# A change to a kernel

A Trainium2 kernel in raw Bass. Each change is traced through the code before it is run; then its result is given, and at the end why.

## The inputs

From the reference program:

~~~python
kernel_name = 'mk_xattn_seq_d2_seqx_r4_15ef7e'
~~~

The reference program's inputs, by name, type and shape:

~~~text
x: float32 [2, 512, 512]
ctx_2048: float32 [2, 1024, 512]
mask_Bx1xSxS2_ff0: float32 [2, 1, 512, 1024]
L0_xattn_Wq: float32 [512, 512]
L0_xattn_bq: float32 [512]
L0_xattn_Wk: float32 [512, 128]
L0_xattn_bk: float32 [128]
L0_xattn_Wv: float32 [512, 128]
L0_xattn_bv: float32 [128]
L0_xattn_Wo: float32 [512, 512]
L0_xattn_bo: float32 [512]
L0_xattn_gamma: float32 [512]
L0_xattn_beta: float32 [512]
L1_xattn_ln1_scale: float32 [512]
L1_xattn_ln1_offset: float32 [512]
L1_xattn_wq1: float32 [512, 2048]
L1_xattn_bq1: float32 [2048]
L1_xattn_wk1: float32 [512, 2048]
L1_xattn_bk1: float32 [2048]
L1_xattn_wv1: float32 [512, 2048]
L1_xattn_bv1: float32 [2048]
L1_xattn_wo1: float32 [2048, 512]
L1_xattn_bo1: float32 [512]
L1_xattn_bias_k1: float32 [1, 1, 16, 128]
L1_xattn_bias_v1: float32 [1, 1, 16, 128]
L1_xattn_ln2_scale: float32 [512]
L1_xattn_ln2_offset: float32 [512]
L1_xattn_wq2: float32 [512, 2048]
L1_xattn_bq2: float32 [2048]
L1_xattn_wk2: float32 [512, 2048]
L1_xattn_bk2: float32 [2048]
L1_xattn_wv2: float32 [512, 2048]
L1_xattn_bv2: float32 [2048]
L1_xattn_wo2: float32 [2048, 512]
L1_xattn_bo2: float32 [512]
L1_xattn_bias_k2: float32 [1, 1, 16, 128]
L1_xattn_bias_v2: float32 [1, 1, 16, 128]
L1_xattn_ln_mlp_scale: float32 [512]
L1_xattn_ln_mlp_offset: float32 [512]
L1_xattn_w_fc1: float32 [512, 2048]
L1_xattn_b_fc1: float32 [2048]
L1_xattn_w_fc2: float32 [2048, 512]
L1_xattn_b_fc2: float32 [512]
~~~

## The kernel

This version passes the check below. Parts that the changes do not touch are left out, as marked.

~~~python
from contextlib import ExitStack
import numpy as np
import concourse.bass as bass
from concourse import mybir
F32 = mybir.dt.float32
F32R = mybir.dt.float32r
BF16 = mybir.dt.bfloat16
F16 = mybir.dt.float16
ALU = mybir.AluOpType
ACT = mybir.ActivationFunctionType
AX = mybir.AxisListType
P = 128
B, L, S, D = 2, 512, 1024, 512
CT, LT, ST = D // P, L // P, S // P
KVH, GROUPS, HD = 8, 4, 16
NH0 = KVH * GROUPS
LAYERS, HEADS, KD = 2, 16, 128
PAIRS = HEADS // 2
F = 2048
FPAIRS = F // 256
SCALE0 = HD ** -0.5
# ... lines 22 to 24 left out
Q_ORDER = (0, 0, 1, 1, 0, 2)
K_ORDER = (0, 1, 0, 1, 2, 0)
STACK = HD * len(Q_ORDER)
VW = 64
STEPS0 = LT * GROUPS
STEPS = 2 * LT
P_Q, P_V = (2, 7, 8, 9), (3, 4, 5, 6)
T_OUT, T_K0, T_K1, T_V, T_START = 0, (4, 5), (6, 7), (8, 9), 10
S_V2, S_Q0, S_Q1, S_EX0, S_EX1, S_V3, U_START = range(7)
# ... lines 34 to 37 left out
L_V, L_OUT1, L_START = (12, 17), (13, 14, 15, 16), 18
E_PV, E_OUT0, E_OUT1 = (0, 1, 4, 7), (2, 3, 5, 6), (8, 9, 10, 11)
U_PROJ0, U_TAIL, U_PAIR, U_LAST, U_MLP = 10, T_START + U_START, 24, L_START + U_START, 2 * FPAIRS
U_LOOP = [U_PROJ0 + U_TAIL + y * ((PAIRS - 1) * U_PAIR + U_LAST) for y in range(LAYERS)]
U_END = [u + (PAIRS - 1) * U_PAIR for u in U_LOOP]
U_B = U_END[-1] + 12 + U_MLP
F_Q0, F_K0, F_Q1, F_K1, F_V = 0, (1, 2), 3, (4, 5), (6, 7, 8, 9)
FS_K0, FS_K1, FS_V, FS_Q0, FS_Q1 = (0, 1), (2, 3), (4, 5, 6, 9), 7, 8
F_PAIR = 10
QK_B = 2 + LAYERS * PAIRS + FPAIRS // 2
V_B = LAYERS * PAIRS
O_B = LAYERS * PAIRS + FPAIRS
TURNS = 2 + LAYERS
TURN_ORDER = (2, 3, 0, 1)
PASSES = ((0, 0), (0, 1), (1, 0))
def build(nc, d):
    with ExitStack() as ctx:
        sems = {}
        def sem(name):
            sems[name] = ctx.enter_context(nc.semaphore(name))
            return sems[name]
        start = (nc.sbuf_base + 31) // 32 * 32
        at = [start]
        def sb(name, shape, dt, n=1):
            size = int(np.prod(shape[1:])) * (2 if dt in (BF16, F16) else 4)
            made = []
            for i in range(n):
                made.append(nc.alloc_sbuf_tensor_at(name if n == 1 else f"{name}{i}", shape, dt, offset=at[0]))
                at[0] += (size + 31) // 32 * 32
            return made[0] if n == 1 else made
        ctxT = sb("ctxT", [P, CT, S], F32R, 2)
        hT = sb("hT", [P, CT, L], F32R, 2)
        x_res = sb("x_res", [P, LT, D], F32)
# ... lines 71 to 73 left out
        stg_o = sb("stg_o", [P, 2, D], F32)
        bv_row = sb("bv_row", [P, 256], F32)
        ident = sb("ident", [P, P], F32)
        zero = sb("zero", [P, 1], F32)
# ... lines 78 to 83 stand in the diff
        mean_var = sb("mean_var", [P, LT, 2], F32)
        lnv = sb("lnv", [P, 5, LT], F32)
        region = at[0]
        q_stack = sb("q_stack", [STACK, NH0, L], BF16)
# ... lines 88 to 97 left out
        w0q = sb("w0q", [P, CT, D], F32R, 2)
        w0kv = sb("w0kv", [P, CT, 256], F32R, 2)
        assert at[0] <= end0
        at[0] = inputs_at = end0
        w0o = sb("w0o", [P, CT, D], F32R, 2)
        parts_at = at[0]
        a0 = sb("a0", [P, LT, D], F32)
        nm0 = sb("nm0", [P, 2], F32)
# ... lines 106 to 111 stand in the diff
        at[0] = inputs_at
        st_ctx = sb("st_ctx", [P, CT, S], F32)
        st_x = sb("st_x", [P, CT, L], F32)
        st_kv = sb("st_kv", [P, CT, 256], F32)
        ends.append(at[0])
        at[0] = region
        wa = sb("wa", [P, 3, CT, 256], F32R, 2)
        wo = sb("wo", [P, 2, D], F32R, 2)
        proj = sb("proj", [P, 512], F32, 2)
        projected_at = at[0]
        kT = [sb(f"kT{h}_", [P, S], F32R, 2) for h in range(2)]
# ... lines 123 to 145 left out
        gT = [[sb(f"gT{k}{i}_", [P, L], F32R, 2) for i in range(2)] for k in range(2)]
        assert at[0] <= turned_at
        assert max(ends) <= nc.sbuf_usable_end, (max(ends), nc.sbuf_usable_end)
        ps_s = [ctx.enter_context(nc.psum_tensor(f"ps_s{i}", [P, S], F32)) for i in range(2)]
        ps_t = [ctx.enter_context(nc.psum_tensor(f"ps_t{i}", [P, 512], F32)) for i in range(2)]
        ps_m = [ctx.enter_context(nc.psum_tensor(f"ps_m{i}", [P, 512], F32)) for i in range(2)]
# ... lines 152 to 164 stand in the diff
        bank_filled = sem("bank_filled")
        bank_free = sem("bank_free")
        part_done = sem("part_done")
        v3_done = sem("v3_done")
        s0_filled, max0_done, exp0_done = sem("s0_filled"), sem("max0_done"), sem("exp0_done")
        t0_filled, t0_hi, t0_lo = sem("t0_filled"), sem("t0_hi"), sem("t0_lo")
        t1_copied, t1_hi, t1_cast, t1_lo = sem("t1_copied"), sem("t1_hi"), sem("t1_cast"), sem("t1_lo")
        pv0_done, pv0_free = sem("pv0_done"), sem("pv0_free")
        a0_done = sem("a0_done")
        row_added = sem("row_added")
        var_done, sqrt_done, ln_done = sem("var_done"), sem("sqrt_done"), sem("ln_done")
        turn_filled, h_done, h_hi, h_lo = sem("turn_filled"), sem("h_done"), sem("h_hi"), sem("h_lo")
        col_done = sem("col_done")
        proj_hi, proj_lo = sem("proj_hi"), sem("proj_lo")
        s_filled, raw_done, nm_done, exp_done = sem("s_filled"), sem("raw_done"), sem("nm_done"), sem("exp_done")
# ... lines 180 to 187 left out
        def f32(t):
            return t.bitcast(F32)
# ... lines 190 to 198 left out
        def _(sp):
            for dst, name in ((cols, "cols"), (cols0, "cols0"), (colf, "colf"), (lnc, "lnc"), (bv0, "bv0")):
                src = d[name]
                sp.dma_start(dst[:], src.partition_broadcast(P) if name == "bv0" else src).then_inc(const_in, 16)
            def apart():
                sp.sem_inc(apart_sp, 1)
            def load_row(k, i):
                sp.wait_ge(row_added, k + 1)
                sp.dma_start(row[:], d["rows"][i, :].partition_broadcast(P)).then_inc(row_in, 16)
            def load_qk(use, src):
                sp.wait_ge(qk_lo, 2 * use + 2)
                sp.dma_start(stg_qk[:], src).then_inc(qk_in, 16)
            def load_v(use, src):
                sp.wait_ge(v_lo, use + 1)
                sp.dma_start(stg_v[:], src).then_inc(v_in, 16)
            def load_o(use, src):
                sp.wait_ge(o_lo, use + 1)
                sp.dma_start(stg_o[:], src).then_inc(o_in, 16)
# ... lines 217 to 227 stand in the diff
                sp.dma_start(x_res[:], d["x"][b, :, :, :]).then_inc(xres_in, 16)
                load_row(b * TURNS, 0)
                sp.dma_start(stg_o[:], d["rows0"].partition_broadcast(P)).then_inc(rows0_in, 16)
                load_qk(b * QK_B + 1, d["w0o"])
                for i in range(6):
                    sp.wait_ge(part_done, b * 6 + i + 1)
                    scr = scr_k[i, :, :, :] if i < 2 else scr_q[i - 2, :, :, :]
                    sp.dma_start(scr, parts[i % 2][:]).then_inc(scr_out, 16)
                    sp.wait_ge(scr_out, 16 * (b * 6 + i + 1))
                    apart()
                    for j in range(len(Q_ORDER)):
                        part = (K_ORDER if i < 2 else Q_ORDER)[j]
# ... lines 240 to 249 left out
                for y in range(LAYERS):
                    pair_loads(y * PAIRS)
                    load_row(b * TURNS + 1 + y, y + 1)
                    if y == 0:
                        sp.wait_ge(row_added, b * TURNS + 3)
                        apart()
                    with sp.Fori(0, PAIRS - 1) as pr:
                        f = y * PAIRS + pr
                        load_o(b * O_B + f, d["wo"][f, :, :, :])
                        pair_loads(f + 1)
                    f = y * PAIRS + PAIRS - 1
# ... lines 261 to 280 stand in the diff
        @block.gpsimd
        def _(pool):
            nc.gpsimd.memset(zero[:], 0.0).then_inc(zero_made, 1)
            pool.wait_ge(zero_made, 1)
# ... lines 285 to 288 left out
            pool.sem_inc(proj_lo, 2)
            pool.sem_inc(qk_lo, 2)
            pool.sem_inc(v_lo, 1)
            pool.sem_inc(o_lo, 1)
            pool.sem_inc(row_added, 1)
            def lo(out, x, hi):
                return nc.gpsimd.tensor_tensor(out, x, f32(hi), ALU.subtract)
# ... lines 296 to 303 left out
            def lo_o(use):
                pool.wait_ge(o_hi, use + 1)
                lo(wo[1][:], stg_o[:], wo[0][:]).then_inc(o_lo, 1)
            def lo_w0(use, w):
                pool.wait_ge(qk_hi, 2 * use + 2)
                flat = [t[:].rearrange("p (s c) n -> p s (c n)", s=2) for t in w]
                lo(flat[1], stg_qk[:], flat[0]).then_inc(qk_lo, 2)
            def add_row(k):
                pool.wait_ge(row_in, 16 * (k + 1))
                nc.gpsimd.tensor_tensor(x_res[:], x_res[:], row[:].unsqueeze(1).to_broadcast([P, LT, D]),
                                        ALU.add).then_inc(row_added, 1)
            def lo_turn(k):
                for i in range(2):
                    pool.wait_ge(h_hi, CT * k + i + 1)
                    c = TURN_ORDER[i]
                    lo(hT[1][:, c, :], h_fea[:, c, :], hT[0][:, c, :]).then_inc(h_lo, 1)
# ... lines 320 to 325 stand in the diff
                lo_w0(b * QK_B + 1, w0o)
                with pool.Fori(0, KVH * STEPS0 // 2) as pr:
                    for i in range(2):
                        t = b * KVH * STEPS0 + 2 * pr + i
                        pool.wait_ge(t1_copied, t + 2)
                        nc.gpsimd.tensor_tensor(p16[i][0][:, 6:8, :], p32[i][:, 2:4, :],
                                                zero[:].unsqueeze(2).to_broadcast([P, 2, P]), ALU.add).then_inc(t1_cast, 1)
# ... lines 333 to 423 left out
        def _(act):
# ... lines 425 to 432 left out
            def split_v(use):
                act.wait_ge(v_in, 16 * (use + 1))
                copy(wa[0][:, 2].rearrange("p c n -> p (c n)"), stg_v[:]).then_inc(v_hi, 1)
            def split_o(use):
                act.wait_ge(o_in, 16 * (use + 1))
                copy(wo[0][:], stg_o[:]).then_inc(o_hi, 1)
            def root(k):
                act.wait_ge(var_done, k + 1)
                nc.scalar.activation(lnv[:, 1, :], lnv[:, 0, :], ACT.Sqrt).then_inc(sqrt_done, 1)
            def turn_hi(k):
                for i, c in enumerate(TURN_ORDER):
                    act.wait_ge(h_done, CT * k + i + 1)
                    copy(hT[0][:, c, :], h_fea[:, c, :]).then_inc(h_hi, 1)
            act.sem_inc(t1_copied, 1)
# ... lines 447 to 461 stand in the diff
                                         scale=-1.0).then_inc(exp0_done, 1)
                def step0(t, ahead):
                    act.wait_ge(pv0_done, t0 + t + 1)
                    act.wait_ge(t0_filled, 2 * (t0 + t) + 1)
                    nc.scalar.activation(p16[t % 2][0][:, 0:4, :], ps_t[t % 2][:].rearrange("p (s n) -> p s n", s=4),
                                         ACT.Copy, scale=P_TOP).then_inc(t0_hi, 1)
                    act.wait_ge(t0_filled, 2 * (t0 + t) + 2)
                    nc.scalar.activation(p32[t % 2][:], ps_t[1 - t % 2][:].rearrange("p (s n) -> p s n", s=4),
                                         ACT.Copy, scale=P_TOP).then_inc(t1_copied, 1)
# ... lines 471 to 485 left out
                for y in range(LAYERS):
# ... lines 487 to 492 left out
                    def exp(t):
                        h, lt, i = t // LT % 2, t % LT, t % STEPS
                        act.wait_ge(nm_done, T + t + 1)
                        nc.scalar.activation(pext[:, i:i + 1], lb[:, h, lt:lt + 1], ACT.Exp,
                                             bias=nm[:, i:i + 1], scale=SCALE1)
                        nc.scalar.activation(p[t % 2][:], ps_s[t % 2][:], ACT.Exp, bias=nm[:, i:i + 1],
                                             scale=SCALE1, accum_out=sums[:, i:i + 1]).then_inc(exp_done, 1)
# ... lines 500 to 515 left out
                    n0 = b * U_B + (U_PROJ0 if y == 0 else U_END[y - 1])
# ... lines 517 to 543 left out
                    with act.Fori(0, PAIRS - 1) as pr:
# ... lines 545 to 547 left out
                        n0 = b * U_B + U_LOOP[y] + pr * U_PAIR
# ... lines 549 to 584 left out
                    n0 = b * U_B + U_END[y]
# ... lines 586 to 610 left out
                def gelu(fp):
                    act.wait_ge(g_lo, (b * FPAIRS + fp) * 2 + 2)
                    for i in range(2):
                        act.wait_ge(bank_filled, b * U_B + U_B - U_MLP + 2 * fp + i + 1)
                        nc.scalar.activation(g[i][:], ps_m[i][:], ACT.Gelu,
                                             bias=colf[:, fp * 2 + i:fp * 2 + i + 1]).then_inc(bank_free, 1)
# ... lines 617 to 620 left out
                for j in range(FPAIRS // 2):
# ... lines 622 to 625 left out
                    act.wait_ge(mlp_out, b * FPAIRS + 2 * j + 1)
                    split_o(b * O_B + V_B + 2 * j + 1)
                    if more:
                        split_qk(b * QK_B + 3 + V_B + j, 1)
                        gelu(2 * j + 2)
                        act.wait_ge(mlp_out, b * FPAIRS + 2 * j + 2)
                        split_o(b * O_B + V_B + 2 * j + 2)
        @block.tensor
        def _(pe):
            def passes(out, lhs, rhs, n_tiles, start=True, stop=True):
                for c in range(n_tiles):
                    for i, (x, y) in enumerate(PASSES):
# ... lines 638 to 643 stand in the diff
                for lt in range(LT):
                    if ready is not None:
                        pe.wait_ge(ln_done, ready + lt + 1)
                    for c in TURN_ORDER:
                        mm = nc.tensor.transpose(turned_bank(c)[:, lt * P:(lt + 1) * P],
                                                 src[:, lt, c * P:(c + 1) * P], ident[:])
                        if lt == LT - 1:
                            mm.then_inc(turn_filled, 1)
            def apart():
                pe.sem_inc(apart_pe, 1)
            pe.wait_ge(const_made, 2)
            pe.sem_inc(pv0_done, 2)
# ... lines 656 to 667 stand in the diff
                    passes(ps_m[P_Q[i] % 2][:], lambda x, c: w0q[x][:, c, i * P:(i + 1) * P],
                           lambda y, c: hT[y][:, c, :], CT).then_inc(bank_filled, 1)
                project_q0(0)
                for i in range(4):
                    free(nb + P_V[i])
                    for s in range(2):
                        st = 2 * i + s
                        mm = passes(ps_m[P_V[i] % 2][:, s * 256:(s + 1) * 256],
                                    lambda x, c: ctxT[x][:, c, st * P:(st + 1) * P],
                                    lambda y, c: w0kv[y][:, c, :], CT)
                    mm.then_inc(bank_filled, 1)
# ... lines 679 to 683 left out
                def scores0(t):
# ... lines 685 to 688 left out
                    for n in range(2):
                        mm = nc.tensor.matmul(ps_s[t % 2][:, n * 512:(n + 1) * 512],
# ... lines 691 to 694 left out
                def turned0(t):
                    pe.wait_ge(exp0_done, t0 + t + 1)
                    for q in range(2):
                        pe.wait_ge((t1_copied, t0_lo)[q], t0 + t + 1)
                        for s in range(4):
                            st = 4 * q + s
                            mm = nc.tensor.transpose(ps_t[(t + q) % 2][:, s * P:(s + 1) * P],
                                                     p0[t % 2][:, st * P:(st + 1) * P], ident[:])
                        mm.then_inc(t0_filled, 1)
                def values0(t):
# ... lines 705 to 708 left out
                    for st in range(ST):
                        if st == ST // 2:
                            pe.wait_ge(t1_lo, t0 + t + 1)
                        for x in range(2):
                            mm = nc.tensor.matmul(ps_m[lt % 2][:, gr * VW:gr * VW + 49], p16[t % 2][x][:, st, :],
# ... lines 714 to 735 left out
                    if t + 3 < STEPS0:
                        scores0(t + 3)
                    values0(t - 1)
                values0(STEPS0 - 1)
# ... lines 740 to 748 stand in the diff
                for y in range(LAYERS):
                    def project(n, slot, h, src, tokens):
                        free(n0 + n)
                        passes(ps_m[n % 2][:], lambda x, c: wa[x][:, slot, c, h * P:(h + 1) * P],
                               lambda q, c: src[q][:, c, tokens], CT).then_inc(bank_filled, 1)
                    def project_k(n, h, i):
                        project(n, 1, h, ctxT, slice(i * 512, (i + 1) * 512))
                    def project_q(n, h):
                        project(n, 0, h, hT, slice(0, L))
                    def project_v(n, i):
                        free(n0 + n)
                        for s in range(2):
                            st = 2 * i + s
                            mm = passes(ps_m[n % 2][:, s * 256:(s + 1) * 256],
# ... lines 763 to 767 left out
                    def extra_logits(n, k, h):
                        free(n0 + n)
                        projected(k)
                        for lt in range(LT):
                            for x in range(2):
                                mm = nc.tensor.matmul(ps_m[n % 2][:, 2 * lt:2 * lt + 2],
# ... lines 774 to 776 left out
                    def scores(t):
                        h, lt = t // LT % 2, t % LT
                        for n in range(2):
                            mm = passes(ps_s[t % 2][:, n * 512:(n + 1) * 512],
# ... lines 781 to 783 left out
                    def turned(t):
                        pe.wait_ge(exp_done, T + t + 1)
                        for q in range(2):
                            pe.wait_ge(t_lo, 2 * (T + t) + q + 1)
                            for s in range(4):
                                st = 4 * q + s
                                mm = nc.tensor.transpose(ps_t[q][:, s * P:(s + 1) * P],
# ... lines 791 to 802 left out
                    def output(ns, h, lts):
                        pe.wait_ge(c_lo, 4 * it + 2 * h + 2)
                        for n, lt in zip(ns, lts):
                            free(n0 + n)
                            passes(ps_m[n % 2][:], lambda x, c: cT[x][:, h, lt * P:(lt + 1) * P],
                                   lambda q, c: wo[q][:, h, :], 1).then_inc(bank_filled, 1)
# ... lines 809 to 811 left out
                    if y == 0:
                        start, vs = T_START, T_V
                        pe.wait_ge(qk_lo, 2 * (b * QK_B + 2) + 4)
                        for i in range(2):
                            project_k(T_K0[i], 0, i)
                        for i in range(2):
                            project_k(T_K1[i], 1, i)
                    else:
                        n0, start, vs = nb + U_END[y - 1], L_START, L_V
                    pe.wait_ge(v_lo, it + 2)
                    for i in range(y, 2):
# ... lines 823 to 830 stand in the diff
                    scores(0)
                    extra_logits(start + S_EX1, FS_Q1, 1)
                    scores(1)
                    project_v(start + S_V3, 3)
# ... lines 835 to 838 left out
                    with pe.Fori(0, PAIRS - 1) as pr:
                        it = b * V_B + f0 + pr
                        f = f0 + pr
                        F0, T = (it + 1) * F_PAIR, it * STEPS
                        n0 = nb + U_LOOP[y] + pr * U_PAIR
# ... lines 844 to 893 left out
                    n0 = nb + U_END[y]
                    more = y + 1 < LAYERS
                    pvs, out0, out1 = (L_PV, L_OUT0, L_OUT1) if more else (E_PV, E_OUT0, E_OUT1)
# ... lines 897 to 918 left out
                    output(out0[1:2], 0, [1])
                    values(pvs[2], 2)
                    output(out0[2:3], 0, [2])
                    if more:
                        project_k(L_K1[1], 1, 1)
                    output(out0[3:4], 0, [3])
                    turned(7)
                    values(pvs[3], 3)
                    if more:
                        pe.wait_ge(v_lo, b * V_B + f0 + PAIRS + 2)
                        project_v(L_V[0], 0)
# ... lines 930 to 943 stand in the diff
                        pe.wait_ge(g_lo, (b * FPAIRS + fp) * 2 + i + 3)
                        for lt in range(LT):
                            mm = passes(ps_s[lt // 2][:, (lt % 2) * 512:(lt % 2 + 1) * 512],
                                        lambda x, c: gT[fp % 2][i][x][:, lt * P:(lt + 1) * P],
                                        lambda q, c: wo[q][:, i, :], 1,
                                        start=fp == 0 and i == 0, stop=fp == FPAIRS - 1 and i == 1)
                    mm.then_inc(mlp_out, 1)
                hidden(0)
                for fp in range(FPAIRS):
                    if fp + 1 < FPAIRS:
                        hidden(fp + 1)
                    product(fp)
        @block.vector
        def _(dve):
            step = [0, 0]
            def link(ins):
                step[1] += 1
                ins.then_inc(dve_step, 1)
# ... lines 962 to 971 stand in the diff
            dve.sem_inc(t0_lo, 1)
            dve.sem_inc(t_lo, 2)
# ... lines 974 to 995 stand in the diff
            def tokens_normal():
                for lt in range(LT):
                    normal(h_tok, lt).then_inc(ln_done, 1)
            def features(k, col):
                def column(i, c):
                    if isinstance(col, int):
                        return lnc[:, col + i * CT + c:col + i * CT + c + 1]
                    return lnc[:, bass.ds(col + i * CT + c, 1)]
                for i, c in enumerate(TURN_ORDER):
                    dve.wait_ge(turn_filled, CT * k + i + 1)
                    nc.vector.tensor_scalar(h_fea[:, c, :], turned_bank(c), column(0, c), column(1, c),
                                            ALU.mult, ALU.add).then_inc(h_done, 1)
                for i in range(2, CT):
                    c = TURN_ORDER[i]
                    dve.wait_ge(h_hi, CT * k + i + 1)
# ... lines 1011 to 1049 stand in the diff
                    link(nc.vector.tensor_copy(dst[1], u))
# ... lines 1051 to 1058 stand in the diff
                    lt, i = t % STEPS0 // GROUPS, t % 2
                    if t >= 2:
                        dve.wait_ge(exp0_done, t0 + t - 1)
                    dve.wait_ge(s0_filled, t0 + t + 1)
                    apart()
                    nc.vector.tensor_tensor_reduce(sm[i][:], ps_s[i][:], mask[:, lt, :], -1.0, 3.0e38,
                                                   ALU.add, ALU.min, nm0[:, i:i + 1]).then_inc(max0_done, 1)
                def lo0(t):
                    dve.wait_ge(t0_hi, t0 + t + 1)
                    part = p16[t % 2]
                    nc.vector.scalar_tensor_tensor(out=part[1][:, 0:4, :],
                                                   in0=ps_t[t % 2][:].rearrange("p (s n) -> p s n", s=4), scalar=P_TOP,
                                                   in1=part[0][:, 0:4, :], op0=ALU.mult, op1=sub).then_inc(t0_lo, 1)
# ... lines 1072 to 1111 left out
                sums0(LT * GROUPS)
                normalised(LT * GROUPS)
                n0 = nb + U_PROJ0
                for i, c in enumerate(TURN_ORDER):
# ... lines 1116 to 1125 stand in the diff
                    def add_column(n, k, kind, h):
                        dve.wait_ge(bank_filled, n0 + n + 1)
                        dve.wait_ge(proj_lo, F0 + k + 1)
                        nc.vector.tensor_scalar(proj[k % 2][:], ps_m[n % 2][:], column(kind, h), None, ALU.add)\
                            .then_inc(bank_free, 1)
                    def add_bv(n, k):
                        dve.wait_ge(bank_filled, n0 + n + 1)
                        dve.wait_ge(proj_lo, F0 + k + 1)
                        nc.vector.tensor_tensor(proj[k % 2][:].rearrange("p (s n) -> p s n", s=2),
                                                ps_m[n % 2][:].rearrange("p (s n) -> p s n", s=2),
                                                bv_row[:].unsqueeze(1).to_broadcast([P, 2, 256]), ALU.add)\
                            .then_inc(bank_free, 1)
# ... lines 1138 to 1157 left out
                    def turned(t):
                        off = (t % 2) * P
                        for q in range(2):
                            dve.wait_ge(t_hi, 2 * (T + t) + q + 1)
                            part = [x[:, 4 * q:4 * q + 4, off:off + P] for x in pT[t // 2 % 2]]
# ... lines 1163 to 1179 left out
                    def output(ns, h, lts):
                        dve.wait_ge(den_done, 4 * it + 2 * h + 2)
                        for n, lt in zip(ns, lts):
                            dve.wait_ge(bank_filled, n0 + n + 1)
                            t = h * LT + lt
                            nc.vector.scalar_tensor_tensor(
                                out=x_res[:, lt, :], in0=ps_m[n % 2][:], scalar=r[:, t:t + 1],
                                in1=x_res[:, lt, :], op0=ALU.mult, op1=ALU.add).then_inc(bank_free, 1)
                    f0 = y * PAIRS
                    it = b * V_B + f0
                    F0, T = it * F_PAIR, it * STEPS
                    at_cols = y * 4 * HEADS
                    if y == 0:
                        start, vs = T_START, T_V
# ... lines 1194 to 1201 stand in the diff
                        for i, (col, op) in enumerate(((mean_var[:, :, 0], sub), (lnv[:, 4, :], ALU.mult))):
                            for lt in range(LT):
                                mm = nc.vector.scalar_tensor_tensor(
                                    out=x_res[:, lt, :], in0=x_res[:, lt, :], scalar=col[:, lt:lt + 1],
# ... lines 1206 to 1218 stand in the diff
                            add_bv(vs[i], FS_V[i])
                    norm(b * TURNS + 1 + y, EPS1, v01)
                    tokens_normal()
                    extra_columns(it)
                    features(b * TURNS + 1 + y, y * 2 * CT)
                    add_bv(start + S_V2, FS_V[2])
                    add_column(start + S_Q0, FS_Q0, 0, 0)
                    add_column(start + S_Q1, FS_Q1, 0, 1)
# ... lines 1227 to 1237 left out
                    with dve.Fori(0, PAIRS - 1) as pr:
                        it = b * V_B + f0 + pr
                        F0, T = (it + 1) * F_PAIR, it * STEPS
                        n0 = nb + U_LOOP[y] + pr * U_PAIR
# ... lines 1242 to 1288 left out
                    n0 = nb + U_END[y]
                    more = y + 1 < LAYERS
                    pvs, out0, out1 = (L_PV, L_OUT0, L_OUT1) if more else (E_PV, E_OUT0, E_OUT1)
                    at_this, at_next = y * 4 * HEADS + (PAIRS - 1) * 2, (y + 1) * 4 * HEADS
                    for t in range(2, STEPS):
# ... lines 1294 to 1309 left out
                        if t == 6:
                            output(out0[2:3], 0, [2])
                        if t in (5, 6) and more:
                            add_column(L_K1[t - 5], FS_K1[t - 5], 1, 1)
                        if t == 6:
                            output(out0[3:4], 0, [3])
                    at_cols = at_this
                    extra_value(pvs[3], 3)
# ... lines 1318 to 1327 stand in the diff
                for fp in range(FPAIRS):
                    for i in range(2):
                        dve.wait_ge(g_hi, (b * FPAIRS + fp) * 2 + i + 1)
                        nc.vector.tensor_tensor(gT[fp % 2][i][1][:], g[i][:], f32(gT[fp % 2][i][0][:]), sub)\
                            .then_inc(g_lo, 1)
                dve.wait_ge(row_added, b * TURNS + 5)
                dve.wait_ge(mlp_out, FPAIRS * (b + 1))
                for lt in range(LT):
                    nc.vector.tensor_tensor(x_res[:, lt, :], ps_s[lt // 2][:, (lt % 2) * 512:(lt % 2 + 1) * 512],
# ... lines 1337 to 1347 stand in the diff
    def tiles(w):
        return w.reshape(-1, P, w.shape[1]).transpose(1, 0, 2)
    def both(name):
        return [i[f"L1_xattn_{name}{y}"] for y in (1, 2)]
    d = {
        "x": x.reshape(B, LT, P, D).transpose(0, 2, 1, 3),
        "xT": x.transpose(0, 2, 1).reshape(B, CT, P, L).transpose(0, 2, 1, 3),
        "ctxT": c.transpose(0, 2, 1).reshape(B, CT, P, S).transpose(0, 2, 1, 3),
        "mask": i["mask_Bx1xSxS2_ff0"].reshape(B, LT, P, S).transpose(0, 2, 1, 3),
        "w0q": tiles(i["L0_xattn_Wq"]).reshape(P, 2, CT * 256),
        "w0o": tiles(i["L0_xattn_Wo"]).reshape(P, 2, CT * 256),
        "w0kv": tiles(np.concatenate([i["L0_xattn_Wk"], i["L0_xattn_Wv"]], axis=1)),
# ... lines 1360 to 1389 left out
~~~

## The check

Each version is built for the chip and then run in the instruction-level simulator with its race detector on. The run must end, and the outputs must be finite and agree with the reference within bounds. A version can fail by a data race, a semaphore race, a deadlock, NaN or inf, wrong values, a read of memory that it has not written, or a refusal by the build. The simulator fills memory that was never written with NaN and refuses most reads of bytes that still belong to an earlier tile.

## Change 1, to the kernel above

~~~diff
--- before.py
+++ after.py
@@ -78,6 +78,7 @@
         cols = sb("cols", [P, LAYERS * 4 * HEADS], F32)
         lnc = sb("lnc", [P, (LAYERS + 1) * 2 * CT], F32)
         cols0 = sb("cols0", [P, 5], F32)
+        cols0q = sb("cols0q", [P, 4], F32)
         colf = sb("colf", [P, F // P], F32)
         bv0 = sb("bv0", [P, P], F32)
         stats = sb("stats", [P, LT, 6], F32)
@@ -106,6 +107,7 @@
         red0 = sb("red0", [P, GROUPS, HD], F32)
         rden0 = sb("rden0", [P, GROUPS], F32)
         tmp0 = sb("tmp0", [P, 512], F32, 2)
+        tmp_lo = sb("tmp_lo", [P, 512], F32)
         ends = [at[0]]
         at[0] = parts_at
         parts = sb("parts", [P, 3, 512], BF16, 2)
@@ -152,13 +154,16 @@
         scr_k = nc.dram_tensor("scr_k", [2, P, 3, 512], BF16, kind="Internal").ap()
         scr_q = nc.dram_tensor("scr_q", [4, P, 3, 512], BF16, kind="Internal").ap()
         const_in = sem("const_in")
-        xres_in, kv_in, ctx_in, x_in = sem("xres_in"), sem("kv_in"), sem("ctx_in"), sem("x_in")
+        xres_in, kv_in, ctx_in, x_in = sem("xres_in"), sem("kv_in"), [sem(f"ctx_in{c}") for c in range(CT)], sem("x_in")
         mask_in, row_in, rows0_in = sem("mask_in"), sem("row_in"), sem("rows0_in")
         qk_in, v_in, o_in, bv_in = sem("qk_in"), sem("v_in"), sem("o_in"), sem("bv_in")
         scr_out, stack_in, stack_rest = sem("scr_out"), sem("stack_in"), sem("stack_rest")
         out_done = sem("out_done")
         const_made, zero_made = sem("const_made"), sem("zero_made")
-        in_hi, in_lo, kv_lo = sem("in_hi"), sem("in_lo"), sem("kv_lo")
+        in_hi = sem("in_hi")
+        kv_lo, ctx_lo, x_lo = sem("kv_lo"), sem("ctx_lo"), sem("x_lo")
+        cols_scaled = sem("cols_scaled")
+        wide_done = sem("wide_done")
         qk_hi, qk_lo = sem("qk_hi"), sem("qk_lo")
         v_hi, v_lo = sem("v_hi"), sem("v_lo")
         o_hi, o_lo = sem("o_hi"), sem("o_lo")
@@ -217,11 +222,15 @@
             def load_bv(k, f):
                 sp.wait_ge(proj_lo, 2 + F_PAIR * k)
                 sp.dma_start(bv_row[:], d["bv"][f, :].partition_broadcast(P)).then_inc(bv_in, 16)
-            def inputs(b):
+            def load_ctx(b, cs):
+                for c in cs:
+                    sp.dma_start(st_ctx[:, c, :], d["ctxT"][b, :, c, :]).then_inc(ctx_in[c], 16)
+            def load_kv(b):
                 sp.dma_start(st_kv[:], d["w0kv"]).then_inc(kv_in, 16)
-                sp.dma_start(st_ctx[:], d["ctxT"][b, :, :, :]).then_inc(ctx_in, 16)
+                load_ctx(b, range(CT // 2))
+            def load_x(b):
+                load_ctx(b, range(CT // 2, CT))
                 sp.dma_start(st_x[:], d["xT"][b, :, :, :]).then_inc(x_in, 16)
-                load_qk(b * QK_B, d["w0q"])
             def batch(b, last):
                 sp.wait_ge(batch_done, b + 1)
                 sp.dma_start(mask[:], d["mask"][b, :, :, :]).then_inc(mask_in, 16)
@@ -261,20 +270,25 @@
                     load_o(b * O_B + f, d["wo"][f, :, :, :])
                 load_row(b * TURNS + 3, 3)
                 load_o(b * O_B + V_B, d["wo"][V_B, :, :, :])
-                for j in range(FPAIRS // 2):
-                    if j < FPAIRS // 2 - 1:
-                        load_qk(b * QK_B + 3 + V_B + j, d["wqk"][V_B + 1 + j, :, :, :])
-                    elif not last:
+                for fp in range(1, FPAIRS):
+                    if fp % 2 == 1 and fp < FPAIRS - 1:
+                        load_qk(b * QK_B + 3 + V_B + fp // 2, d["wqk"][V_B + 1 + fp // 2, :, :, :])
+                    load_o(b * O_B + V_B + fp, d["wo"][V_B + fp, :, :, :])
+                    if fp == FPAIRS - 3 and not last:
                         sp.wait_ge(h_lo, CT * (b * TURNS + 4))
-                        inputs(b + 1)
-                    for fp in range(2 * j + 1, min(2 * j + 3, FPAIRS)):
-                        load_o(b * O_B + V_B + fp, d["wo"][V_B + fp, :, :, :])
+                        load_kv(b + 1)
+                    if fp == FPAIRS - 2 and not last:
+                        load_x(b + 1)
+                if not last:
+                    load_qk((b + 1) * QK_B, d["w0q"])
                 for lt in range(LT):
                     sp.wait_ge(out_ready, b * LT + lt + 1)
                     sp.dma_start(d["out"][b, :, lt, :], x_res[:, lt, :]).then_inc(out_done, 16)
                 sp.wait_ge(out_done, 16 * LT * (b + 1))
                 apart()
-            inputs(0)
+            load_kv(0)
+            load_x(0)
+            load_qk(0, d["w0q"])
             with sp.Fori(0, B - 1) as b:
                 batch(b, False)
             batch(B - 1, True)
@@ -320,6 +334,9 @@
             with pool.Fori(0, B) as b:
                 pool.wait_ge(in_hi, b * (CT + 2) + 1)
                 lo(w0kv[1][:], st_kv[:], w0kv[0][:]).then_inc(kv_lo, 1)
+                for c in range(CT):
+                    pool.wait_ge(in_hi, b * (CT + 2) + 1 + c + 1)
+                    lo(ctxT[1][:, c, :], st_ctx[:, c, :], ctxT[0][:, c, :]).then_inc(ctx_lo, 1)
                 lo_w0(b * QK_B, w0q)
                 pool.wait_ge(xres_in, 16 * (b + 1))
                 add_row(b * TURNS)
@@ -447,15 +464,34 @@
             with act.Fori(0, B) as b:
                 act.wait_ge(kv_in, 16 * (b + 1))
                 copy(w0kv[0][:], st_kv[:]).then_inc(in_hi, 1)
-                act.wait_ge(ctx_in, 16 * (b + 1))
                 for c in range(CT):
+                    act.wait_ge(ctx_in[c], 16 * (b + 1))
                     copy(ctxT[0][:, c, :], st_ctx[:, c, :]).then_inc(in_hi, 1)
                 act.wait_ge(x_in, 16 * (b + 1))
                 copy(hT[0][:], st_x[:]).then_inc(in_hi, 1)
                 split_w0(b * QK_B, w0q)
-                act.wait_ge(in_lo, (b + 1) * (CT + 1))
+                act.wait_ge(ctx_lo, CT * (b + 1))
+                act.wait_ge(x_lo, b + 1)
                 act.wait_ge(kv_lo, b + 1)
+                act.wait_ge(cols_scaled, 1)
+                def wide(i, n, col, scale):
+                    act.wait_ge(bank_filled, nb + n + 1)
+                    act.wait_ge(bank_free, nb + n + 2)
+                    if i >= 2:
+                        act.wait_ge(part_done, b * 6 + i - 1)
+                        act.wait_ge(scr_out, 16 * (b * 6 + i - 1))
+                    nc.scalar.activation(tmp0[i % 2][:], ps_m[n % 2][:], ACT.Identity, bias=col, scale=scale)
+                    nc.scalar.activation(parts[i % 2][:, 0, :], ps_m[n % 2][:], ACT.Identity, bias=col,
+                                         scale=scale).then_inc(wide_done, 1)
+                    act.wait_ge(wide_done, b * 6 + i + 1)
+                    act.sem_inc(bank_free, 1)
+                nb = b * U_B
+                for i in range(2):
+                    wide(i, i, cols0[:, 4:5], 1.0)
+                wide(2, P_Q[0], cols0q[:, 0:1], SCALE0)
                 split_w0(b * QK_B + 1, w0o)
+                for i in range(1, 4):
+                    wide(2 + i, P_Q[i], cols0q[:, i:i + 1], SCALE0)
                 def exp0(t):
                     act.wait_ge(max0_done, t0 + t + 1)
                     nc.scalar.activation(p0[t % 2][:], sm[t % 2][:], ACT.Exp, bias=nm0[:, t % 2:t % 2 + 1],
@@ -638,6 +674,19 @@
                         mm = nc.tensor.matmul(out, lhs(x, c), rhs(y, c), start=start and c == 0 and i == 0,
                                               stop=stop and c == n_tiles - 1 and i == 2)
                 return mm
+            def normed(out, w, k, h_left=False):
+                def mm(i, c, x, first, last):
+                    h = hT[x[1]][:, c, :] if h_left is False else hT[x[1]][:, c, h_left]
+                    l, r = (w(x[0], c), h) if h_left is False else (h, w(x[0], c))
+                    return nc.tensor.matmul(out, l, r, start=first, stop=last)
+                for i, c in enumerate(TURN_ORDER):
+                    pe.wait_ge(h_hi, CT * k + i + 1)
+                    mm(i, c, (0, 0), i == 0, False)
+                    mm(i, c, (1, 0), False, False)
+                pe.wait_ge(h_lo, CT * (k + 1))
+                for i, c in enumerate(TURN_ORDER):
+                    last = mm(i, c, (0, 1), False, i == CT - 1)
+                return last
             def free(n):
                 pe.wait_ge(bank_free, n + 1)
             def turn(k, src, ready=None):
@@ -656,12 +705,16 @@
             with pe.Fori(0, B) as b:
                 nb = b * U_B
                 pe.wait_ge(kv_lo, b + 1)
-                pe.wait_ge(in_lo, b * (CT + 1) + CT)
                 for i in range(2):
                     free(nb + i)
-                    passes(ps_m[i][:], lambda x, c: w0kv[x][:, c, 0:P],
-                           lambda y, c: ctxT[y][:, c, i * 512:(i + 1) * 512], CT).then_inc(bank_filled, 1)
-                pe.wait_ge(in_lo, (b + 1) * (CT + 1))
+                    for c in range(CT):
+                        if i == 0:
+                            pe.wait_ge(ctx_lo, b * CT + c + 1)
+                        mm = passes(ps_m[i][:], lambda x, _: w0kv[x][:, c, 0:P],
+                                    lambda y, _: ctxT[y][:, c, i * 512:(i + 1) * 512], 1,
+                                    start=c == 0, stop=c == CT - 1)
+                    mm.then_inc(bank_filled, 1)
+                pe.wait_ge(x_lo, b + 1)
                 pe.wait_ge(qk_lo, 2 * (b * QK_B) + 4)
                 def project_q0(i):
                     free(nb + P_Q[i])
@@ -740,9 +793,10 @@
                 n0 = nb + U_PROJ0
                 pe.wait_ge(a0_done, KVH * LT * (b + 1))
                 turn(b * TURNS, a0)
-                pe.wait_ge(h_lo, CT * (b * TURNS + 1))
                 pe.wait_ge(qk_lo, 2 * (b * QK_B) + 6)
-                for lt in range(LT):
+                free(n0 + T_OUT)
+                normed(ps_m[T_OUT % 2][:], lambda x, c: w0o[x][:, c, :], b * TURNS, slice(0, P)).then_inc(bank_filled, 1)
+                for lt in range(1, LT):
                     free(n0 + T_OUT + lt)
                     passes(ps_m[(T_OUT + lt) % 2][:], lambda x, c: hT[x][:, c, lt * P:(lt + 1) * P],
                            lambda y, c: w0o[y][:, c, :], CT).then_inc(bank_filled, 1)
@@ -823,8 +877,9 @@
                         project_v(vs[i], i)
                     turn(b * TURNS + 1 + y, h_tok, (b * 3 + y) * LT)
                     project_v(start + S_V2, 2)
-                    pe.wait_ge(h_lo, CT * (b * TURNS + 2 + y))
-                    project_q(start + S_Q0, 0)
+                    free(n0 + start + S_Q0)
+                    normed(ps_m[(start + S_Q0) % 2][:], lambda x, c: wa[x][:, 0, c, 0:P], b * TURNS + 1 + y)\
+                        .then_inc(bank_filled, 1)
                     project_q(start + S_Q1, 1)
                     pe.wait_ge(col_done, 2 * (it + 1))
                     extra_logits(start + S_EX0, FS_Q0, 0)
@@ -930,14 +985,15 @@
                     output(out1, 1, range(LT))
                 n0 = nb + U_B - U_MLP
                 turn(b * TURNS + 3, h_tok, (b * 3 + 2) * LT)
-                pe.wait_ge(h_lo, CT * (b * TURNS + 4))
                 def hidden(fp):
                     slot = fp % 2
                     pe.wait_ge(qk_lo, 2 * (b * QK_B + 2 + V_B + fp // 2) + slot + 3)
                     for i in range(2):
                         free(n0 + 2 * fp + i)
-                        passes(ps_m[i][:], lambda x, c: wa[x][:, slot, c, i * P:(i + 1) * P],
-                               lambda q, c: hT[q][:, c, :], CT).then_inc(bank_filled, 1)
+                        w = lambda x, c: wa[x][:, slot, c, i * P:(i + 1) * P]
+                        mm = (normed(ps_m[i][:], w, b * TURNS + 3) if fp == 0 and i == 0 else
+                              passes(ps_m[i][:], w, lambda q, c: hT[q][:, c, :], CT))
+                        mm.then_inc(bank_filled, 1)
                 def product(fp):
                     pe.wait_ge(o_lo, b * O_B + V_B + fp + 2)
                     for i in range(2):
@@ -962,10 +1018,6 @@
                 dve.wait_ge(dve_step, step[0] + step[1])
             def apart():
                 dve.sem_inc(apart_dve, 1)
-            def section(start, count=None):
-                if count is not None:
-                    assert step[1] == count, (step[1], count)
-                step[0], step[1] = start, 0
             sub = ALU.subtract
             dve.sem_inc(bank_free, 2)
             dve.sem_inc(pv0_free, 2)
@@ -974,22 +1026,28 @@
             dve.sem_inc(g_lo, 2)
             dve.sem_inc(batch_done, 1)
             dve.wait_ge(const_in, 16 * 5)
-            def norm(k, eps, between):
-                for lt in range(LT):
-                    mm = nc.vector.bn_stats(stats[:, lt, :], x_res[:, lt, :])
+            nc.vector.tensor_scalar(cols0q[:], cols0[:, 0:4], SCALE0, None, ALU.mult).then_inc(cols_scaled, 1)
+            def summed(add, n):
+                for lt in range(LT + 1):
+                    if lt < LT:
+                        add(lt)
+                    if lt > 0:
+                        dve.wait_ge(bank_free, n + lt + 2)
+                        apart()
+                        mm = nc.vector.bn_stats(stats[:, lt - 1, :], x_res[:, lt - 1, :])
                 link(mm)
                 apart()
+            def norm(k, eps, between):
                 for lt in range(LT):
                     mm = nc.vector.bn_aggr(mean_var[:, lt, :], stats[:, lt, :])
                 link(mm)
-                nc.vector.tensor_scalar(lnv[:, 0, :], mean_var[:, :, 1], eps, None, ALU.add).then_inc(var_done, 1)
+                nc.vector.tensor_scalar(lnv[:, 0, :], mean_var[:, :, 1], eps, 0.25, ALU.add, ALU.mult).then_inc(var_done, 1)
                 between()
                 dve.wait_ge(sqrt_done, k + 1)
                 link(nc.vector.reciprocal(lnv[:, 2, :], lnv[:, 1, :]))
                 link(nc.vector.tensor_tensor(lnv[:, 2, :], lnv[:, 2, :], lnv[:, 0, :], ALU.mult))
                 link(nc.vector.tensor_tensor(lnv[:, 3, :], lnv[:, 2, :], lnv[:, 1, :], ALU.add))
                 link(nc.vector.reciprocal(lnv[:, 4, :], lnv[:, 3, :]))
-                link(nc.vector.tensor_scalar(lnv[:, 4, :], lnv[:, 4, :], 2.0, None, ALU.mult))
             def normal(out, lt):
                 return nc.vector.tensor_scalar(out[:, lt, :], x_res[:, lt, :], mean_var[:, lt, 0:1],
                                                lnv[:, 4, lt:lt + 1], sub, ALU.mult)
@@ -1011,39 +1069,28 @@
                     nc.vector.tensor_tensor(hT[1][:, c, :], h_fea[:, c, :], f32(hT[0][:, c, :]), sub).then_inc(h_lo, 1)
             with dve.Fori(0, B) as b:
                 nb = b * U_B
-                section(b * DVE_B)
-                for c in range(CT):
-                    dve.wait_ge(in_hi, b * (CT + 2) + 1 + c + 1)
-                    nc.vector.tensor_tensor(ctxT[1][:, c, :], st_ctx[:, c, :], f32(ctxT[0][:, c, :]), sub)\
-                        .then_inc(in_lo, 1)
+                step[:] = b * DVE_B, 0
                 dve.wait_ge(in_hi, (b + 1) * (CT + 2))
-                nc.vector.tensor_tensor(hT[1][:], st_x[:], f32(hT[0][:]), sub).then_inc(in_lo, 1)
-                def three_parts(i, n, col, scale):
-                    dve.wait_ge(bank_filled, nb + n + 1)
-                    t, u = tmp0[0][:], tmp0[1][:]
-                    link(nc.vector.tensor_scalar(t, ps_m[n % 2][:], col, scale, ALU.add, ALU.mult))
-                    dve.sem_inc(bank_free, 1)
-                    if i >= 2:
-                        dve.wait_ge(scr_out, 16 * (b * 6 + i - 1))
-                    part = parts[i % 2]
-                    link(nc.vector.tensor_copy(part[:, 0, :], t))
+                nc.vector.tensor_tensor(hT[1][:], st_x[:], f32(hT[0][:]), sub).then_inc(x_lo, 1)
+                def three_parts(i):
+                    dve.wait_ge(wide_done, b * 6 + i + 1)
+                    apart()
+                    t, u, part = tmp0[i % 2][:], tmp_lo[:], parts[i % 2]
                     link(nc.vector.tensor_tensor(u, t, part[:, 0, :], sub))
                     link(nc.vector.tensor_copy(part[:, 1, :], u))
                     nc.vector.tensor_tensor(part[:, 2, :], u, part[:, 1, :], sub).then_inc(part_done, 1)
                     dve.wait_ge(part_done, b * 6 + i + 1)
-                for i in range(2):
-                    three_parts(i, i, cols0[:, 4:5], 1.0)
-                three_parts(2, P_Q[0], cols0[:, 0:1], SCALE0)
+                for i in range(3):
+                    three_parts(i)
                 nc.vector.memset(v3[:, :, :, 48:49], 1.0).then_inc(v3_done, 1)
                 for i in range(4):
                     dve.wait_ge(bank_filled, nb + P_V[i] + 1)
-                    t = tmp0[0][:, 0:256].rearrange("p (s n) -> p s n", s=2)
                     bank = ps_m[P_V[i] % 2][:].rearrange("p (s n) -> p s n", s=2)
-                    link(nc.vector.tensor_tensor(t, bank[:, :, P:256],
+                    link(nc.vector.tensor_tensor(tmp_lo[:, 0:256].rearrange("p (s n) -> p s n", s=2), bank[:, :, P:256],
                                                  bv0[:].unsqueeze(1).to_broadcast([P, 2, P]), ALU.add))
                     dve.sem_inc(bank_free, 1)
-                    t = tmp0[0][:, 0:256].rearrange("p (s a e) -> p s a e", s=2, e=HD)
-                    u = tmp0[1][:, 0:256].rearrange("p (s a e) -> p s a e", s=2, e=HD)
+                    t, u = [tmp_lo[:, x * 256:(x + 1) * 256].rearrange("p (s a e) -> p s a e", s=2, e=HD)
+                            for x in range(2)]
                     dst = [v3[:, 2 * i:2 * i + 2, :, x * HD:(x + 1) * HD] for x in range(3)]
                     link(nc.vector.tensor_copy(dst[0], t))
                     link(nc.vector.tensor_tensor(u, t, dst[0], sub))
@@ -1051,8 +1098,7 @@
                     nc.vector.tensor_tensor(dst[2], u, dst[1], sub).then_inc(v3_done, 1)
                     dve.wait_ge(v3_done, b * 5 + i + 2)
                 for i in range(1, 4):
-                    three_parts(2 + i, P_Q[i], cols0[:, i:i + 1], SCALE0)
-                section(b * DVE_B + DVE_PROJ0, DVE_PROJ0)
+                    three_parts(2 + i)
                 dve.wait_ge(mask_in, 16 * (b + 1))
                 apart()
                 def maxima0(t):
@@ -1116,10 +1162,11 @@
                     dve.wait_ge(h_hi, CT * (b * TURNS) + i + 1)
                     nc.vector.tensor_tensor(hT[1][:, c, :], turned_bank(c), f32(hT[0][:, c, :]), sub).then_inc(h_lo, 1)
                 dve.wait_ge(row_added, b * TURNS + 2)
-                for lt in range(LT):
+                def add_out(lt):
                     dve.wait_ge(bank_filled, n0 + T_OUT + lt + 1)
                     nc.vector.tensor_tensor(x_res[:, lt, :], ps_m[(T_OUT + lt) % 2][:], x_res[:, lt, :], ALU.add)\
                         .then_inc(bank_free, 1)
+                summed(add_out, n0 + T_OUT)
                 for y in range(LAYERS):
                     def column(kind, h):
                         return cols[:, bass.ds(at_cols + kind * HEADS + h, 1)]
@@ -1194,8 +1241,6 @@
                         def k0():
                             for i in range(2):
                                 add_column(T_K0[i], FS_K0[i], 1, 0)
-                        dve.wait_ge(bank_free, n0 + LT + 2)
-                        apart()
                         norm(b * TURNS, EPS0, k0)
                         dve.wait_ge(rows0_in, 16 * (b + 1))
                         apart()
@@ -1206,13 +1251,15 @@
                                     in1=stg_o[:, i, :], op0=op, op1=(ALU.mult, ALU.add)[i])
                             link(mm)
                             if i == 0:
-                                for i in range(2):
-                                    add_column(T_K1[i], FS_K1[i], 1, 1)
+                                for j in range(2):
+                                    add_column(T_K1[j], FS_K1[j], 1, 1)
+                        apart()
+                        for lt in range(LT):
+                            mm = nc.vector.bn_stats(stats[:, lt, :], x_res[:, lt, :])
+                        link(mm)
+                        apart()
                     else:
                         n0, start, vs = nb + U_END[y - 1], L_START, L_V
-                        dve.wait_ge(bank_free, n0 + L_OUT1[LT - 1] + 3)
-                        apart()
-                    section(b * DVE_B + DVE_PROJ0 + DVE_OUT0 + y * DVE_NORM, DVE_OUT0 if y == 0 else DVE_NORM)
                     def v01():
                         dve.wait_ge(bv_in, 16 * (it + 1))
                         for i in range(y, 2):
@@ -1318,10 +1365,7 @@
                     if more:
                         dve.wait_ge(bv_in, 16 * (it + 2))
                         add_bv(L_V[0], FS_V[0])
-                    output(out1, 1, range(LT))
-                section(b * DVE_B + DVE_PROJ0 + DVE_OUT0 + LAYERS * DVE_NORM, DVE_NORM)
-                dve.wait_ge(bank_free, nb + U_B - U_MLP + 2)
-                apart()
+                    summed(lambda lt: output(out1[lt:lt + 1], 1, [lt]), n0 + out1[0])
                 norm(b * TURNS + 3, EPS1, lambda: None)
                 tokens_normal()
                 features(b * TURNS + 3, LAYERS * 2 * CT)
@@ -1337,11 +1381,8 @@
                                             x_res[:, lt, :], ALU.add).then_inc(out_ready, 1)
                 dve.wait_ge(out_ready, LT * (b + 1))
                 dve.sem_inc(batch_done, 1)
-                assert step[1] == DVE_NORM, step
-DVE_NORM = 2 + 5
-DVE_PROJ0 = 6 * 4 + 4 * 4
-DVE_OUT0 = DVE_NORM + 2
-DVE_B = DVE_PROJ0 + DVE_OUT0 + (LAYERS + 1) * DVE_NORM
+                assert step[1] == DVE_B, step
+DVE_B = 6 * 2 + 4 * 4 + (LAYERS + 2) * 6 + 2
 def laid_out(inputs):
     i = {k: np.asarray(v) for k, v in inputs.items()}
     x, c = i["x"], i["ctx_2048"]
~~~

### Trace

1. The diff in order.
   - `cols0q` [P,4] and `tmp_lo` [P,512] are added in SBUF.
   - `ctx_in` becomes four semaphores. `in_lo` is replaced by `ctx_lo` and `x_lo`. `cols_scaled` and `wide_done` are new.
   - SP: context loads are per chunk; `load_kv` and `load_x` move to fp 5 and fp 6; the `w0q` load moves to the end.
   - Pool: takes over the `ctxT[1]` subtraction.
   - ACT: new `wide` drains `ps_m` uses 0, 1, 2, 7, 8, 9 into `tmp0` and `parts`, and increments `bank_free`.
   - PE: new `normed`; per-chunk `ctx_lo` waits.
   - DVE: `cols0q`, `summed`, a rescaled `norm`, a shorter `three_parts`, a new `DVE_B`.

2. Space. `cols0q` takes 32 padded bytes and `tmp_lo` takes 2048. The limits depend on left-out lines, so no total can be formed; the growth is small.

3. Do the new SP loads keep their guards? Uses of `load_qk` fall at fp 1, 3, 5 with `fp // 2` = 0, 1, 2, as j = 0, 1, 2 before. `load_o` still runs 1 to 7. `sp.wait_ge(h_lo, CT * (b * TURNS + 4))` still precedes every input load for batch b + 1. What else overlays `st_kv` and `st_ctx` at fp 5 is left out. Each chunk has its own semaphore reaching 16*(b+1), so no two DMAs in flight share a count.

4. Is Pool's chunk subtraction ordered? Chunk c waits `in_hi` ≥ 6b+c+2, reached after the kv copy and copies 0..c. It increments `ctx_lo`, and PE waits `b * CT + c + 1` before chunk c. For i = 1 all four waits have passed. Operands are all SBUF, so Pool is legal. `start=c == 0` and `stop=c == CT - 1` keep one accumulation group per bank.

5. Does `wide` overwrite live staging bytes? `tmp0` and `parts` share the region of `st_ctx`, `st_x` and `st_kv`. ACT first waits `ctx_lo`, `x_lo` and `kv_lo` for the whole batch, so the readers are done. `cols0q` is written by DVE with `.then_inc(cols_scaled, 1)`, and ACT waits for 1.

6. Slot reuse in `wide`: i = 2 waits `part_done` ≥ 6b+1 and `scr_out` ≥ 16(6b+1), which is part 0 consumed and stored; i = 5 waits 6b+4, which is part 3. DVE reads `tmp0` after `wide_done`, carried by the second activation of the pair. The Trainium skill page on PSUM says the ScalarE queue is strict FIFO, as `exp` also uses it. Identity gives `SCALE0*ps + SCALE0*col`, equal to the old add-then-multiply.

7. The `bank_free` ledger. DVE seeds 2; `free(n)` waits n+1, so `free(4)` at b = 0 waits for 5, meaning use 2 is released. Uses by engine are now 0, 1, 2 ACT; 3, 4, 5, 6 DVE; 7, 8, 9 ACT. Handover DVE to ACT: `wide(3)` has n = 7 and waits `bank_free` ≥ 9, which needs use 6 released. Those increments are ordered.

8. Handover ACT to DVE, use 2 to use 3. Is DVE's increment for use 3 behind ACT's for use 2? ACT runs `act.wait_ge(wide_done, b * 6 + i + 1)` and then `act.sem_inc(bank_free, 1)`, taking 4 to 5. DVE runs `three_parts(2)`, whose only wait on another engine is `wide_done` ≥ 3. That value comes from the activation, not from the later ACT increment. DVE then waits `bank_filled` ≥ 4. PE fills use 3 after `free(3)`, value 4, which needs only uses 0 and 1. DVE's next `dve.sem_inc(bank_free, 1)` therefore has no predecessor that includes ACT's increment.

9. Does another wait close it? `part_done` and `v3_done` in this stretch are DVE's own, and `apart()` only increments. No printed DVE line between waits on `bank_free` or on something ACT emits after its increment. PE's `free(4)` for ≥ 5 can thus be met by ACT's increment for use 2 or by DVE's for use 3. The bytes are not at risk: DVE passed `wide_done`, so ACT had finished reading bank 0. The fault is in the count, since which increment makes 5 is undetermined.

10. Use 9 to use 10: ACT's last increment precedes its `exp0` work, and DVE reaches `add_out` after waits on `exp0_done`. That handover is ordered.

11. `summed`: trip lt waits `n + lt + 2`. For T_OUT, n = 10 and lt = 1 waits 13, which is use 10 released, before `bn_stats` of row 0; lt = 4 waits 16. For the final layer, n0+8+4+2 equals the old `U_B - U_MLP + 2`. The values agree.

12. `norm`: lnv0 = v/4, the root is s/2, its reciprocal times v/4 is about s/2, the sum is s and the reciprocal 1/s. The dropped factor 2 is accounted for. Links: 6×2 + 16 + 4×6 + 2 = 54, which is the new `DVE_B`.

13. `normed`: hi·hi and lo·hi follow `h_hi` per column, and the `hT[1]` products follow `h_lo` for the whole turn. Start is the first product and stop the last, so the sum keeps its three passes. The call sites free the bank first.

14. Deadlock: `wide(2)` needs `scr_out` for part 0, which SP reaches after the `w0o` load. That load waits only for Pool's `w0q` half, already ahead, so no cycle appears.

15. Weighing. Values, staging and counts close. The open place is `bank_free` between use 2 on ACT and use 3 on DVE: `wide` waits for earlier releases and DVE has no matching wait. It is present on every batch as an unordered pair of increments under PE's `free(4)`. The forecast is a semaphore race.

Verdict before the run: it fails with a semaphore race (chance of passing: 36 in 100).

### Result

The version failed with a semaphore race.

~~~text
SemaphoreRace: DVE (I-8242) increments semaphore 134:bank_free from 5 to 6 and is not ordered after PE (I-3252)'s wait for it >= 5, which can be met by Activation (I-1322) (incremented it to 5) and also by this update: on hardware the wait may pass after either.
~~~

## Trying a fix

Step 8 found it: ACT's `sem_inc` for use 2 makes 5, DVE's for use 3 goes from 5 to 6, and PE's wait is `free(4)`. DVE needs the `bank_free` wait that `wide` has; the printed handovers at uses 7 and 10 are ordered.

~~~diff
--- before.py
+++ after.py
@@ -1086,4 +1086,5 @@
                 for i in range(4):
                     dve.wait_ge(bank_filled, nb + P_V[i] + 1)
+                    dve.wait_ge(bank_free, nb + P_V[i] + 2)
                     bank = ps_m[P_V[i] % 2][:].rearrange("p (s n) -> p s n", s=2)
                     link(nc.vector.tensor_tensor(tmp_lo[:, 0:256].rearrange("p (s n) -> p s n", s=2), bank[:, :, P:256],
~~~

For use 3 DVE now waits for `bank_free` >= nb + 5, so its increment follows ACT's for use 2. For uses 4 to 6 the wait counts DVE's own earlier increments. ACT releases use 2 right after `wide_done`, without needing DVE past `three_parts(0)`, so no cycle appears. No space or `DVE_B` count changes. The remaining risk is a second fault hidden behind this one, in the moved input loads or in left-out lines. Chance of passing: 85 in 100.

The patched version passed the check.

The run confirms that the added wait removes the reported race and hides no second fault in the simulator; the patched version was not run on a chip. The patch cures the fault, with slightly more order than needed. For use 3 the wait also holds back the read of the bank, though only `dve.sem_inc(bank_free, 1)` needed it. For uses 4 to 6 it repeats DVE's own order. No other printed place needs mending.

## Why change 1 failed

An increment that a wait did not count is safe when it is ordered after that wait, or after the increments that the wait counted; this follows from how a wait for at least a count works. Before the change DVE made every release of uses 0 to 9, so its program order kept the count. A chip looks unharmed here: `wide_done` ≥ 3 already means bank 0 was read. Until ACT's increment lands, PE's next waits may be met by DVE's releases alone, but DVE makes those in order and each comes after its own bank was read.

The trace in hindsight. Step 8 decided it, with step 7's ledger, and step 9's finding that the count and not the bytes is at fault agrees with the code. Step 5 is loose: by the printed sizes `w0o` covers `st_ctx` exactly, so `parts` lies over `st_x` and `tmp0` over `st_kv`, and neither overlaps `st_ctx`; its conclusion stands. The figures recount: step 11's 13 and 16, and step 12's 12 + 16 + 24 + 2 = 54. Step 2, and step 3's overlay of `st_kv` and `st_ctx`, rested on left-out lines; the patched version leaves both unchanged and passes in the simulator. The trace named no second fault, and the run showed none.

To carry over. When a change moves some releases of a shared counting semaphore to another engine, check at each handover where a wait counts the previous engine's increment and not the next engine's that the next engine's increment is ordered after the previous engine's increment, or else after that wait. An order only after the previous engine's data is ready is not enough.
